# A change to a kernel

A Trainium2 kernel in raw Bass. Each change is traced through the code before it is run; then its result is given, and at the end why.

## The inputs

From the reference program:

~~~python
kernel_name = 'mk_decoder_postln_d1_seqx_r8_88a288'
~~~

The reference program's inputs, by name, type and shape:

~~~text
x: float32 [32, 64, 128]
ctx_1024: float32 [32, 64, 128]
mask_BxS2_fk1: float32 [32, 64]
L0_attn_W_aiv: float32 [128, 3072]
L0_attn_decay_bias: float32 [1024]
L0_attn_W_mix: float32 [1024, 128]
L0_attn_b_mix: float32 [128]
L0_xattn_Wp: float32 [128, 128]
L0_xattn_bp: float32 [128]
L0_ffn_routing_W: float32 [8, 128]
L0_ffn_expert_bias: float32 [8]
L0_ffn_sW1: float32 [128, 64]
L0_ffn_sb1: float32 [64]
L0_ffn_sW2: float32 [64, 128]
L0_ffn_sb2: float32 [128]
L0_ffn_rW1: float32 [8, 128, 64]
L0_ffn_rb1: float32 [8, 64]
L0_ffn_rW2: float32 [8, 64, 128]
L0_ffn_rb2: float32 [8, 128]
~~~

## The kernel

This version passes the check below. Parts that the changes do not touch are left out, as marked.

~~~python
import concourse.bass as bass
from concourse import mybir
from contextlib import ExitStack
def decoder_layer(nc, x, ctx_in, mask, w_aiv, decay_bias, w_mix, b_mix, wp, bp, routing_w,
                  expert_bias, s_w1, s_b1, s_w2, s_b2, r_w1, r_b1, r_w2, r_b2, out):
    F32, BF16, U32 = mybir.dt.float32, mybir.dt.bfloat16, mybir.dt.uint32
    ALU, ACT, AXX = mybir.AluOpType, mybir.ActivationFunctionType, mybir.AxisListType.X
    B, S, D = x.shape
    P = 128
    SEQ_T = P // S
    TILES = B * S // P
    TG = 4
    GROUPS = TILES // TG
    TOK = TG * P
    SEQ_G = TG * SEQ_T
    REC = w_mix.shape[0]
    CT = REC // P
    PAD = S + 1
    LEN = SEQ_G * PAD
    NH = 16
    DK = D // NH
    HH = NH // 2
    PAIRS = HH // 2
    UNITS = 2 * TG
    VC = DK + 1
    E, HID = r_b1.shape
    MT = E * HID // P
    EPS, TINY, CLAMP = 1e-5, 1e-10, 1e-4
    GSTART = 1.0 / TINY
    NEG = -1e9
    with ExitStack() as stack:
        def sb(name, shape, dt=F32):
            return stack.enter_context(nc.sbuf_tensor(name, shape, dt))
        def sem(name):
            return stack.enter_context(nc.semaphore(name))
# ... lines 36 to 47 left out
        NV = CT + MT + 1 + TILES
        R_B1, R_MASK = CT, CT + MT + 1
        vec_rows = sb("vec_rows", [NV, P])
        vec = sb("vec", [P, NV])
# ... lines 52 to 77 left out
        PB = 4
# ... lines 79 to 86 left out
        r2 = sb("r2", [P, TG, D])
        x2 = sb("x2", [P, TG, D])
# ... lines 89 to 98 left out
        r3 = sb("r3", [P, TG, D])
        y_out = r3
        norm_sb = {n: (sb(f"st{n}", [P, TG, 6]), sb(f"mv{n}", [P, TG, 2]),
                       sb(f"ln{n}", [P, TG]), sb(f"rstd{n}", [P, TG])) for n in (1, 2, 3)}
        bank = [stack.enter_context(nc.psum_tensor(f"bank{n}", [P, 512], F32)) for n in range(8)]
        ZA, ZI, ZV, SC, TR, PV, CB, MX = bank
        x_in = [sem(f"x_in{g}") for g in range(GROUPS)]
        ctx_in_s = [sem(f"ctx_in{g}") for g in range(GROUPS)]
        key_in = sem("key_in")
        waiv_in = [sem(f"waiv_in{n}") for n in range(4)]
        small_in = sem("small_in")
        w_in = sem("w_in")
        out_done = sem("out_done")
        ident_made = sem("ident_made")
        const_made = sem("const_made")
        pool_step = sem("pool_step")
        dve_const = sem("dve_const")
        prep_tr = sem("prep_tr")
        prep_copied = sem("prep_copied")
        xb_made = sem("xb_made")
# ... lines 119 to 126 left out
        dev_made = {n: sem(f"dev_made{n}") for n in (1, 2, 3)}
        rstd_made = {n: sem(f"rstd_made{n}") for n in (1, 2, 3)}
        xn_made = {n: sem(f"xn_made{n}") for n in (1, 2, 3)}
# ... lines 130 to 140 left out
        route_step = sem("route_step")
        sp_made, act_made, cf_made = sem("sp_made"), sem("act_made"), sem("cf_made")
        cfT_ready, cfT_made = sem("cfT_ready"), sem("cfT_made")
        cb_ready, hid_ready, silu_made, hw_made = sem("cb_ready"), sem("hid_ready"), sem("silu_made"), sem("hw_made")
        y_ready = sem("y_ready")
        w_in_act = sem("w_in_act")
        kb_made = sem("kb_made")
        pick_step = sem("pick_step")
        eps_col = sb("eps_col", [P, 1])
        PREP = ["vec", "mask", "x0", "wp", "rw", "bias"] + [f"x{g}" for g in range(1, GROUPS)] + \
               [f"c{g}" for g in range(GROUPS)]
        prep_at = lambda name: PREP.index(name) + 1
        prep_bank = lambda n: (SC, MX, TR, PV)[n % 4]
        PREP_BIAS, PREP_ALL = prep_at("bias"), len(PREP)
        PREP_X = [prep_at(f"x{g}") for g in range(GROUPS)]
        EARLY = prep_at("x0")
        SMALL = 12
        DVE_CONSTS = 13
        ROUTE = 5
        PICK = 6
        seqs = lambda buf, ct: buf[:, ct, :].rearrange("p (s k) -> p s k", k=PAD)[:, :, 1:PAD]
        flat = lambda ap: ap.rearrange("p t d -> p (t d)")
        toks = lambda ap: ap.rearrange("p (s k) -> p s k", k=S)
        tile = lambda ap, t: ap[:, t * P:(t + 1) * P]
        def head_start(engine, *sems):
            for s in sems:
                engine.sem_inc(s, 1)
        def groups(body, engine):
            body(0, None, None)
            body(1, 0, None)
            with engine.Fori(2, GROUPS) as i:
                body(i, i - 1, i - 2)
            body(None, GROUPS - 1, GROUPS - 2)
            body(None, None, GROUPS - 1)
        first = lambda g: isinstance(g, int) and g == 0
        block = stack.enter_context(nc.Block())
        @block.sync
        def _(sp):
            sp.sem_inc(out_done, 16)
            tok = lambda a: a.rearrange("(t b) s d -> (b s) t d", b=SEQ_T)
            w3 = w_aiv.rearrange("d (p c) -> d p c", p=3)
            sp.dma_start(x_nat[:, 0:TG, :], tok(x)[:, 0:TG, :]).then_inc(x_in[0], 16)
            for n in range(4):
                cols = slice(n * REC // 4, (n + 1) * REC // 4)
                sp.dma_start(waiv_sb[:, :, cols], w3[:, :, cols]).then_inc(waiv_in[n], 16)
            for g in range(1, GROUPS):
                ts = slice(g * TG, (g + 1) * TG)
                sp.dma_start(x_nat[:, ts, :], tok(x)[:, ts, :]).then_inc(x_in[g], 16)
            for g in range(GROUPS):
                ts = slice(g * TG, (g + 1) * TG)
                sp.dma_start(ctx_nat[:, ts, :], tok(ctx_in)[:, ts, :]).then_inc(ctx_in_s[g], 16)
            for half in range(2):
                sp.dma_start(ctx_key[half * S:(half + 1) * S, :, :],
                             ctx_in.rearrange("b s d -> s b d")).then_inc(key_in, 16)
            sp.dma_start(w1_sb[:, 0:E * HID].rearrange("d (e h) -> d e h", e=E),
                         r_w1.rearrange("e d h -> d e h")).then_inc(w_in, 16)
            sp.dma_start(w1_sb[:, E * HID:], s_w1).then_inc(w_in, 16)
            sp.dma_start(w2_sb[:, 0:MT, :], r_w2.rearrange("(m e) h d -> (e h) m d", e=2)).then_inc(w_in, 16)
            sp.dma_start(w2_sb[0:HID, MT, :], s_w2).then_inc(w_in, 16)
            sp.wait_ge(dve_const, 4)
            sp.dma_start(b2_sb[0:E, :], r_b2).then_inc(w_in, 16)
            sp.dma_start(b2_sb[E:E + 1, :], s_b2.rearrange("(a d) -> a d", a=1)).then_inc(w_in, 16)
            out_t = out.rearrange("(t b) s d -> (b s) t d", b=SEQ_T)
            with sp.Fori(0, GROUPS) as g:
                sp.wait_ge(xn_made[3], g * TG + TG + 1)
                sp.dma_start(out_t[:, bass.ds(g * TG, TG), :], y_out[:, :, :]).then_inc(out_done, 16)
            sp.wait_ge(out_done, 16 * GROUPS + 16)
        @block.gpsimd
        def _(pool):
            head_start(pool, v2_made)
            steps = [0]
            def step(ins):
                steps[0] += 1
                ins.then_inc(pool_step, 1)
                pool.wait_ge(pool_step, steps[0])
            step(nc.gpsimd.memset(ident[:, :], 0.0))
            nc.gpsimd.affine_select(out=ident[:, :], in_=ident[:, :], compare_op=ALU.not_equal, fill=1.0, base=0,
# ... lines 218 to 226 left out
            nc.gpsimd.affine_select(out=sel[:, :, :].rearrange("e m (b h) -> e m b h", b=2),
                                    in_=sel[:, :, :].rearrange("e m (b h) -> e m b h", b=2),
                                    compare_op=ALU.not_equal, fill=1.0, base=0,
                                    pattern=[[-2, MT], [-1, 2], [0, HID]], channel_multiplier=1).then_inc(const_made, 1)
            step(nc.gpsimd.memset(ind[:, :], 0.0))
            nc.gpsimd.affine_select(out=ind[:, :].rearrange("b (c q) -> b c q", c=SEQ_T),
                                    in_=ind[:, :].rearrange("b (c q) -> b c q", c=SEQ_T),
                                    compare_op=ALU.not_equal, fill=1.0, base=0,
                                    pattern=[[-1, SEQ_T], [0, S]], channel_multiplier=1).then_inc(const_made, 1)
            nc.gpsimd.iota(iota_i[:, :], pattern=[[0, TG], [1, E]], base=0, channel_multiplier=0).then_inc(const_made, 1)
            for n in range(TG):
                step(nc.gpsimd.memset(v2[n][:, :, :, :], 0.0))
                step(nc.gpsimd.memset(v2[n][0:S, :, :, DK:VC], 1.0))
                step(nc.gpsimd.memset(v2[n][S:P, :, :, VC + DK:2 * VC], 1.0))
            def square(g, ct):
                pool.wait_ge(a_clamped, g * CT + ct + 1)
                if not first(g):
                    pool.wait_ge(h_made, (g - 1) * CT + ct + 1)
                nc.gpsimd.tensor_tensor(seqs(q_buf, ct), seqs(a_buf, ct), seqs(a_buf, ct), ALU.mult).then_inc(a2_made, 1)
            def keys(g, t):
                if not (first(g) and t < 2):
                    pool.wait_ge(score_ready, g * UNITS + 2 * (t - 1) + 1)
                nc.gpsimd.tensor_tensor(kexp[t % 2][:, :, :],
                                        cT[:, bass.ds(g * TG + t, 1), :].to_broadcast([P, HH, P]),
                                        kmask[:, :, None].to_broadcast([P, HH, P]), ALU.mult).then_inc(kexp_made, 1)
            def values2(g, t):
                if not first(g):
                    pool.wait_ge(pv_ready, (g - 1) * UNITS + 2 * t + 2 + 1)
                pool.wait_ge(kexp_made, g * TG + t + 1)
                for half in range(2):
                    rows = slice(half * S, (half + 1) * S)
                    seq = bass.ds((g * TG + t) * SEQ_T, SEQ_T)
                    src = ctx_key[rows, seq, :].rearrange("k b (n h d) -> k b n h d", h=2, d=DK)[:, :, :, half, :]
                    nc.gpsimd.tensor_tensor(v2[t][rows, :, :, half * VC:half * VC + DK], src,
                                            mask_key[rows, seq][:, :, None, None].to_broadcast([S, SEQ_T, HH, DK]),
                                            ALU.mult).then_inc(v2_made, 1)
                    pool.wait_ge(v2_made, 2 * (g * TG + t) + half + 1 + 1)
            def iteration(gA, gB, gC):
                A, Bs = gA is not None, gB is not None
                for q in range(TG):
# ... lines 267 to 272 left out
                if first(gA):
                    for g in range(GROUPS):
                        pool.wait_ge(prep_copied, PREP_BIAS)
                        pool.wait_ge(prep_copied, PREP_X[g])
                        xg = x_nat[:, g * TG:(g + 1) * TG, :]
                        nc.gpsimd.tensor_tensor(xg, xg, bias_bc[:, None, 0:D].to_broadcast([P, TG, D]),
                                                ALU.add).then_inc(xb_made, 1)
                    pool.wait_ge(prep_copied, PREP_ALL)
                    pool.wait_ge(key_in, 32)
                if A:
                    for t in range(2):
                        keys(gA, t)
                        values2(gA, t)
            groups(iteration, pool)
        @block.tensor
        def _(pe):
            def prep(n):
                name, to = PREP[n], prep_bank(n)
                if n >= 4:
                    pe.wait_ge(prep_copied, n - 3)
                if name == "vec":
                    pe.wait_ge(small_in, 16 * SMALL)
                    pe.wait_ge(dve_const, 1)
                    last = nc.tensor.transpose(to[:, 0:NV], vec_rows[:, :], ident[0:NV, 0:NV])
                elif name == "mask":
                    last = nc.tensor.transpose(to[:, 0:B], mask_rows[:, :, :].rearrange("b c s -> b (c s)"), ident[0:B, 0:B])
                elif name == "wp":
                    last = nc.tensor.transpose(to[:, 0:D], wp_nat[:, :], ident[:, :])
                elif name == "rw":
                    last = nc.tensor.transpose(to[:, 0:E], rw_nat[:, :], ident[0:E, 0:E])
                elif name == "bias":
                    pe.wait_ge(dve_const, 7)
                    last = nc.tensor.matmul(to[:, 0:2 * D + E], ones_row[:, :], row_bias[:, :], start=True, stop=True)
                else:
                    src, came = (x_nat, x_in) if name[0] == "x" else (ctx_nat, ctx_in_s)
                    g = int(name[1:])
                    pe.wait_ge(came[g], 16)
                    for t in range(TG):
                        last = nc.tensor.transpose(tile(to, t), src[:, g * TG + t, :], ident[:, :])
                last.then_inc(prep_tr, 1)
            def project(g, ct):
                if first(g):
                    pe.wait_ge(waiv_in[ct // 2], 16)
                for p, (z, ready) in enumerate(((ZA, za_ready), (ZI, zi_ready), (ZV, zv_ready))):
                    if not (first(g) and ct == 0):
                        pe.wait_ge((a_made, i_made, iv_made)[p], g * CT + ct)
                    nc.tensor.matmul(z[:, :], waiv_sb[:, p, ct * P:(ct + 1) * P], xT[:, bass.ds(g * TOK, TOK)],
                                     start=True, stop=True).then_inc(ready, 1)
            def mix(gA, gC, ct):
                if ct == 0:
                    if first(gA):
                        pe.wait_ge(w_in_act, 16)
                    else:
                        pe.wait_ge(res_made[1], gA)
                    if gC is not None:
                        pe.wait_ge(hw_made, gC * MT + MT + 1)
                pe.wait_ge(h_made, gA * CT + ct + 1)
                states = h_buf[:, ct, :].rearrange("p (s k) -> p s k", k=PAD)[:, :, 1:PAD]
                last = nc.tensor.matmul(CB[:, :], wmix_sb[:, ct, :], states, start=(ct == 0), stop=(ct == CT - 1))
                if ct == CT - 1:
                    last.then_inc(mix_ready, 1)
# ... lines 334 to 338 left out
            def scores(g, u):
                t, half = divmod(u, 2)
                if u == 0:
                    pe.wait_ge(x1T_made, g + 1)
                if half == 0:
                    pe.wait_ge(kexp_made, g * TG + t + 1)
                if u:
                    pe.wait_ge(shifted, g * UNITS + u)
                elif not first(g):
                    pe.wait_ge(res_made[2], g)
                pe.nop(nofuse=True)
                nc.tensor.matmul(SC[:, :], ind[:, :],
                                 key_bias[:, bass.ds(g * TG + t, 1), :].to_broadcast([P, HH, S]),
                                 start=True, stop=False, skip_group_check=True)
                rows = slice(half * S, (half + 1) * S)
                for b in range(SEQ_T):
                    last = nc.tensor.matmul(SC[b * S:(b + 1) * S, :], x1T[rows, t * P + b * S:t * P + (b + 1) * S],
                                            kexp[t % 2][rows, :, b * S:(b + 1) * S],
                                            start=False, stop=True, skip_group_check=True)
                last.then_inc(score_ready, 1)
            def turn_probs(g, u):
                pe.wait_ge(exp_made, g * UNITS + u + 1)
                pe.wait_ge(pT_made, g * UNITS + u + 1)
                for p in range(PAIRS):
                    last = nc.tensor.transpose(tile(TR, p), tile(prob[u % PB], p), ident[:, :])
                last.then_inc(pT_ready, 1)
            def values(g, u):
                t, half = divmod(u, 2)
                pe.wait_ge(pT_made, g * UNITS + u + 1 + 1)
                if half == 0:
                    pe.wait_ge(v2_made, 2 * (g * TG + t + 1) + 1)
                    pe.wait_ge(attn_made, g * TG + t + 1)
                for p in range(PAIRS):
                    pair = half * PAIRS + p
                    for b in range(SEQ_T):
                        last = nc.tensor.matmul(PV[b * S:(b + 1) * S, pair * 2 * VC:(pair + 1) * 2 * VC],
                                                probT[u % 2][:, p * P + b * S:p * P + (b + 1) * S],
                                                v2[t][:, b, pair, :], start=True, stop=True)
                last.then_inc(pv_ready, 1)
# ... lines 378 to 381 left out
            def turn_attn(g):
                pe.wait_ge(attn_made, g * TG + TG + 1)
                pe.wait_ge(pT_made, g * UNITS + UNITS + 1)
                turn(TR, attn).then_inc(attnT_ready, 1)
# ... lines 386 to 392 left out
            def turn_x2(g):
                pe.wait_ge(xn_made[2], g * TG + TG + 1)
                pe.wait_ge(res_made[3], g + 1)
                turn(MX, x2).then_inc(x2T_ready, 1)
# ... lines 397 to 403 left out
            def hidden(g, m):
                width = P if m < MT else HID
                if m == 1:
                    pe.wait_ge(lg_made, g + 1)
                elif m >= 2:
                    pe.wait_ge(silu_made, g * (MT + 1) + m - 1 + 1)
                nc.tensor.matmul((MX, CB)[m % 2][0:width, :], w1_sb[:, m * P:m * P + width], x2T[:, :],
                                 start=True, stop=True).then_inc(hid_ready, 1)
# ... lines 412 to 417 left out
            def spread_cf(g, m):
                if m == 0:
                    pe.wait_ge(cfT_made, g + 1)
                else:
                    pe.wait_ge(hw_made, g * MT + m + 1)
                nc.tensor.matmul(CB[:, :], sel[:, m, :], cfT[:, :], start=True, stop=True).then_inc(cb_ready, 1)
            def experts_out(g, part):
                if part == 0:
                    pe.wait_ge(silu_made, (g + 1) * (MT + 1) + 1)
                if part >= 2:
                    pe.wait_ge(hw_made, g * MT + part)
                for t in range(TG):
                    if part == 0:
                        lhsT, rhs = tile(cfT, t), b2_sb[:, :]
                    elif part == 1:
                        lhsT, rhs = tile(hs[0:HID, MT, :], t), w2_sb[0:HID, MT, :]
                    else:
                        lhsT, rhs = tile(hw[:, part - 2, :], t), w2_sb[:, part - 2, :]
                    last = nc.tensor.matmul(tile(MX, t), lhsT, rhs, start=(part == 0 and t == 0),
                                            stop=(part == MT + 1), skip_group_check=True)
                if part == MT + 1:
                    last.then_inc(y_ready, 1)
# ... lines 440 to 546 left out
                    out_proj(gB)
                if C:
                    experts_out(gC, 5)
                if A:
                    mix(gA, gC, 1)
                    mix(gA, gC, 2)
                    mix(gA, gC, 3)
                    mix(gA, gC, 4)
                    mix(gA, gC, 5)
            head_start(pe, score_ready, pT_ready, pv_ready, attnT_ready, x1T_ready)
            pe.wait_ge(ident_made, 1)
            pe.wait_ge(small_in, 16 * SMALL)
            for n in range(EARLY):
                prep(n)
            pe.wait_ge(prep_copied, EARLY)
            groups(iteration, pe)
        @block.scalar
        def _(act):
            head_start(act, silu_made, pT_made, dev_made[1], dev_made[2], dev_made[3])
            row = lambda v: v.rearrange("(a n) -> a n", a=1)
            act.wait_ge(dve_const, 2)
            act.dma_start(vec_rows[0:CT, :], decay_bias.rearrange("(c p) -> c p", p=P)).then_inc(small_in, 16)
            act.dma_start(vec_rows[R_B1:R_B1 + MT, :], r_b1.rearrange("(m e) h -> m (e h)", e=2)).then_inc(small_in, 16)
            act.dma_start(vec_rows[R_B1 + MT:R_B1 + MT + 1, 0:HID], row(s_b1)).then_inc(small_in, 16)
            act.dma_start(vec_rows[R_MASK:NV, :], mask.rearrange("(t b) s -> t (b s)", b=SEQ_T)).then_inc(small_in, 16)
            for c in range(SEQ_T):
                act.dma_start(mask_rows[:, c, :], mask).then_inc(small_in, 16)
            act.dma_start(mask_pair[:, :, :], mask.rearrange("(t b) s -> b t s", b=SEQ_T)).then_inc(small_in, 16)
            act.dma_start(row_bias[0:1, 0:D], row(b_mix)).then_inc(small_in, 16)
            act.dma_start(row_bias[0:1, D:2 * D], row(bp)).then_inc(small_in, 16)
            act.dma_start(row_bias[0:1, 2 * D:], row(expert_bias)).then_inc(small_in, 16)
            act.dma_start(wp_nat[:, :], wp).then_inc(small_in, 16)
            act.dma_start(rw_nat[:, :], routing_w).then_inc(small_in, 16)
            act.dma_start(wmix_sb[:, :, :], w_mix.rearrange("(c p) d -> p c d", p=P)).then_inc(w_in_act, 16)
            def prep_copy(n):
                name, src = PREP[n], prep_bank(n)
                dst = {"vec": vec[:, :], "mask": mask_key[:, :], "wp": wpT[:, :], "rw": rwT[:, :], "bias": bias_bc[:, :]}.get(name)
# ... lines 584 to 588 left out
            def gates(g, ct):
                act.wait_ge(za_ready, g * CT + ct + 1)
                if not first(g):
                    act.wait_ge(h_made, (g - 1) * CT + ct + 1)
                nc.scalar.activation(seqs(a_buf, ct), toks(ZA[:, :]), ACT.Sigmoid, bias=vec[:, ct:ct + 1]).then_inc(a_made, 1)
                act.wait_ge(zi_ready, g * CT + ct + 1)
                if not first(g):
                    act.wait_ge(sig_made, (g - 1) * CT + ct + 1)
                nc.scalar.activation(iv_buf[:, ct, :], ZI[:, :], ACT.Sigmoid).then_inc(i_made, 1)
            def gate_sqrt(g, ct):
                act.wait_ge(a2_made, g * CT + ct + 1)
                nc.scalar.activation(seqs(q_buf, ct), seqs(q_buf, ct), ACT.Sqrt, bias=1.0, scale=-1.0).then_inc(s_made, 1)
            def exps(g, u):
                act.wait_ge(shifted, g * UNITS + u + 1)
                nc.scalar.activation(prob[u % PB][:, :], prob[u % PB][:, :], ACT.Exp).then_inc(exp_made, 1)
            def probs_turned(g, u):
                act.wait_ge(pT_ready, g * UNITS + u + 1 + 1)
                act.wait_ge(pv_ready, g * UNITS + max(0, u - 1) + 1)
                nc.scalar.activation(probT[u % 2][:, :], TR[:, :], ACT.Copy).then_inc(pT_made, 1)
            def deviation(n, g):
                act.wait_ge(mv_made[n], g * TG + TG)
                act.wait_ge(rstd_made[n], g + 1)
                nc.scalar.activation(norm_sb[n][2][:, :], norm_sb[n][1][:, :, 1], ACT.Sqrt,
                                     bias=eps_col[:, :]).then_inc(dev_made[n], 1)
            def mix_copied(g):
                act.wait_ge(mix_ready, g + 1)
                act.wait_ge(score_ready, g * UNITS + 1)
                nc.scalar.activation(mixT[:, :], CB[:, :], ACT.Copy).then_inc(mixT_made, 1)
            def x1_copied(g):
                act.wait_ge(x1T_ready, g + 2)
                nc.scalar.activation(x1T[:, :], TR[:, :], ACT.Copy).then_inc(x1T_made, 1)
            def attn_copied(g):
                act.wait_ge(attnT_ready, g + 2)
                nc.scalar.activation(attnT[:, :], TR[:, :], ACT.Copy).then_inc(attnT_made, 1)
            def x2_copied(g):
                act.wait_ge(x2T_ready, g + 1)
                nc.scalar.activation(x2T[:, :], MX[:, :], ACT.Copy).then_inc(x2T_made, 1)
            def route_exp(g):
                act.wait_ge(nabs_made, g + 1)
                nc.scalar.activation(rt[1][:, :, :], rt[0][:, :, :], ACT.Exp).then_inc(expl_made, 1)
            def route_ln(g):
                act.wait_ge(route_step, g * ROUTE + 1)
                nc.scalar.activation(rt[3][:, :, :], rt[2][:, :, :], ACT.Ln).then_inc(ln1p_made, 1)
            def route_sqrt(g):
                act.wait_ge(sp_made, g + 1)
                nc.scalar.activation(rt[9][:, :, :], rt[8][:, :, :], ACT.Sqrt).then_inc(act_made, 1)
            def combine_copied(g):
                act.wait_ge(cfT_ready, g + 1)
                nc.scalar.activation(cfT[0:E + 1, :], CB[0:E + 1, :], ACT.Copy).then_inc(cfT_made, 1)
# ... lines 638 to 716 left out
                    gate_sqrt(gA, 7)
                if first(gA):
                    for n in range(EARLY, len(PREP)):
                        prep_copy(n)
                if Bs:
                    attn_copied(gB)
                    deviation(2, gB)
                if C:
                    deviation(3, gC)
            def silu(g, m):
                width = P if m < MT else HID
                act.wait_ge(hid_ready, g * (MT + 1) + m + 1)
                nc.scalar.activation(hs[0:width, m, :], (MX, CB)[m % 2][0:width, :], ACT.Silu,
                                     bias=vec[0:width, R_B1 + m:R_B1 + m + 1]).then_inc(silu_made, 1)
            for n in range(EARLY):
                prep_copy(n)
            act.wait_ge(prep_copied, EARLY)
            act.wait_ge(dve_const, DVE_CONSTS)
            groups(iteration, act)
        @block.vector
        def _(dve):
            head_start(dve, attn_made, hw_made, res_made[3], rstd_made[1], rstd_made[2], rstd_made[3], xn_made[1], xn_made[2], xn_made[3])
            nc.vector.memset(vec_rows[:, :], 0.0).then_inc(dve_const, 1)
            nc.vector.memset(row_bias[:, :], 0.0).then_inc(dve_const, 1)
            nc.vector.memset(ones_row[:, :], 0.0).then_inc(dve_const, 1)
            nc.vector.memset(b2_sb[:, :], 0.0).then_inc(dve_const, 1)
            nc.vector.memset(key_bias[:, :, :], 0.0).then_inc(dve_const, 1)
            nc.vector.memset(cfT[:, :], 0.0).then_inc(dve_const, 1)
            dve.wait_ge(dve_const, 3)
            nc.vector.memset(ones_row[0:1, :], 1.0).then_inc(dve_const, 1)
            nc.vector.memset(eps_col[:, :], EPS).then_inc(dve_const, 1)
            nc.vector.memset(cf[:, :, E:], 1.0).then_inc(dve_const, 1)
            pads = lambda buf: buf.rearrange("p (s k) -> p s k", k=PAD)[:, :, 0]
            nc.vector.memset(restart[:, :], 0.0).then_inc(dve_const, 1)
            nc.vector.memset(a_buf[:, :, :].rearrange("p c (s k) -> p (c s) k", k=PAD)[:, :, 0], 0.0).then_inc(dve_const, 1)
            nc.vector.memset(q_buf[:, :, :].rearrange("p c (s k) -> p (c s) k", k=PAD)[:, :, 0], 0.0).then_inc(dve_const, 1)
            dve.wait_ge(dve_const, 10)
            nc.vector.memset(pads(restart[:, :]), GSTART).then_inc(dve_const, 1)
            dve.wait_ge(small_in, 16 * SMALL)
            nc.vector.tensor_scalar(key_bias[0:SEQ_T, :, :], mask_pair[:, :, :], 0.0, NEG, ALU.is_equal, ALU.mult).then_inc(kb_made, 1)
            dve.wait_ge(const_made, 3)
            nc.vector.tensor_copy(flat(iota_f[:, :, :]), iota_i[:, :]).then_inc(kb_made, 1)
            dve.wait_ge(dve_const, DVE_CONSTS)
            dve.wait_ge(kb_made, 2)
            def clamp_gate(g, ct):
                dve.wait_ge(a_made, g * CT + ct + 1)
                nc.vector.tensor_scalar(seqs(a_buf, ct), seqs(a_buf, ct), TINY, 1.0, ALU.max, ALU.min).then_inc(a_clamped, 1)
                dve.wait_ge(i_made, g * CT + ct + 1)
                dve.wait_ge(zv_ready, g * CT + ct + 1)
                nc.vector.tensor_tensor(iv_buf[:, ct, :], ZV[:, :], iv_buf[:, ct, :], ALU.mult).then_inc(iv_made, 1)
            def scan_decay(g, ct):
                dve.wait_ge(a_clamped, g * CT + ct + 1)
                if not first(g) and ct == 0:
                    dve.wait_ge(mix_ready, g)
                nc.vector.tensor_tensor_scan(h_buf[:, ct, :], a_buf[:, ct, :], restart[:, :], 0.0,
                                             ALU.mult, ALU.add).then_inc(g_made, 1)
            def scan_state(g, ct):
                at = g * CT + ct + 1
                dve.wait_ge(s_made, at)
                dve.wait_ge(iv_made, at)
                nc.vector.scalar_tensor_tensor(seqs(q_buf, ct), seqs(q_buf, ct), CLAMP, toks(iv_buf[:, ct, :]),
                                               ALU.max, ALU.mult).then_inc(sig_made, 1)
                dve.wait_ge(sig_made, at)
                dve.wait_ge(g_made, at)
                nc.vector.scalar_tensor_tensor(q_buf[:, ct, :], h_buf[:, ct, :], 1.0, q_buf[:, ct, :],
                                               ALU.min, ALU.mult).then_inc(u_made, 1)
                dve.wait_ge(u_made, at)
                nc.vector.tensor_tensor_scan(h_buf[:, ct, :], a_buf[:, ct, :], q_buf[:, ct, :], 0.0,
                                             ALU.mult, ALU.add).then_inc(h_made, 1)
            def shift(g, u):
                s3 = lambda a: a.rearrange("p (h k) -> p h k", k=S)
                dve.wait_ge(score_ready, g * UNITS + u + 1 + 1)
                nc.vector.tensor_reduce(smax[:, u % 2, :], s3(SC[:, :]), AXX, ALU.max).then_inc(max_made, 1)
                dve.wait_ge(max_made, g * UNITS + u + 1)
                dve.wait_ge(pT_ready, g * UNITS + max(0, u - PB + 1) + 1)
                nc.vector.tensor_tensor(s3(prob[u % PB][:, :]), s3(SC[:, :]),
                                        smax[:, u % 2, :].unsqueeze(2).to_broadcast([P, HH, S]),
                                        ALU.subtract).then_inc(shifted, 1)
            def attend(g, t):
                pv = PV[:, 0:NH * VC].rearrange("p (h c) -> p h c", c=VC)
                dve.wait_ge(pv_ready, g * UNITS + 2 * t + 2 + 1)
                nc.vector.reciprocal(rden[:, t % 2, :], pv[:, :, DK]).then_inc(rden_made, 1)
                dve.wait_ge(rden_made, g * TG + t + 1)
                dve.wait_ge(maskq_made, g + 1)
                nc.vector.tensor_scalar(rdenm[:, t % 2, :], rden[:, t % 2, :], mask_q[:, t:t + 1], None,
                                        ALU.mult).then_inc(rdenm_made, 1)
                dve.wait_ge(rdenm_made, g * TG + t + 1)
                if t == 0:
                    dve.wait_ge(attnT_ready, g + 1)
                nc.vector.tensor_tensor(attn[:, t, :].rearrange("p (h c) -> p h c", c=DK), pv[:, :, 0:DK],
                                        rdenm[:, t % 2, :].unsqueeze(2).to_broadcast([P, NH, DK]),
                                        ALU.mult).then_inc(attn_made, 1)
            def stats(n, g, r):
                st, mv, ln, rs = norm_sb[n]
                dve.wait_ge(res_made[n], g + (2 if n == 3 else 1))
                for t in range(TG):
                    nc.vector.bn_stats(st[:, t, :], r[:, t, :]).then_inc(st_made[n], 1)
                dve.wait_ge(dev_made[n], g + 1)
                for t in range(TG):
                    dve.wait_ge(st_made[n], g * TG + t + 1)
                    dve.nop(nofuse=True)
                    nc.vector.bn_aggr(mv[:, t, :], st[:, t, :]).then_inc(mv_made[n], 1)
            def normalise(n, g, r, xn):
                st, mv, ln, rs = norm_sb[n]
                dve.wait_ge(dev_made[n], g + 2)
                nc.vector.reciprocal(rs[:, :], ln[:, :]).then_inc(rstd_made[n], 1)
                dve.wait_ge(rstd_made[n], g + 2)
                for t in range(TG):
                    nc.vector.tensor_scalar(xn[:, t, :], r[:, t, :], mv[:, t, 0:1], rs[:, t:t + 1],
                                            ALU.subtract, ALU.mult).then_inc(xn_made[n], 1)
            def residual1(g):
                dve.wait_ge(mix_turned, g + 1)
                dve.wait_ge(x1T_ready, g + 1)
                dve.wait_ge(xb_made, g + 1)
                nc.vector.tensor_tensor(flat(r1[:, :, :]), CB[:, :],
                                        x_nat[:, bass.ds(g * TG, TG), :].rearrange("p t d -> p (t d)"),
                                        ALU.add).then_inc(res_made[1], 1)
                stats(1, g, r1)
            def norm1(g):
                normalise(1, g, r1, x1)
            def residual2(g):
                dve.wait_ge(wp_ready, g + 1)
                if not first(g):
# ... lines 840 to 844 left out
                stats(2, g, r2)
            def route_logits(g):
                dve.wait_ge(lg_ready, g + 1)
                nc.vector.tensor_tensor(lg[:, :, :], CB[:, 0:TG * E].rearrange("p (t e) -> p t e", e=E),
                                        bias_bc[:, None, 2 * D:].to_broadcast([P, TG, E]), ALU.add).then_inc(lg_made, 1)
                dve.wait_ge(lg_made, g + 1)
                nc.vector.scalar_tensor_tensor(rt[0][:, :, :], lg[:, :, :], -1.0, lg[:, :, :], ALU.mult, ALU.min).then_inc(nabs_made, 1)
                for t in range(TG):
                    nc.vector.max(top[:, t, :], lg[:, t, :]).then_inc(top_made, 1)
                for t in range(TG):
                    dve.wait_ge(top_made, g * TG + t + 1)
                    dve.nop(nofuse=True)
                    nc.vector.max_index(top_i[:, t, :], top[:, t, :], lg[:, t, :]).then_inc(topi_made, 1)
                dve.wait_ge(topi_made, g * TG + TG)
                nc.vector.tensor_copy(top_f[:, :, :], top_i[:, :, :]).then_inc(topf_made, 1)
            e, u, dlt, dg, rc = rt[1], rt[2], rt[4], rt[5], rt[6]
            def route_log(g):
                step = lambda n: dve.wait_ge(route_step, g * ROUTE + n)
                dve.wait_ge(expl_made, g + 1)
                nc.vector.tensor_scalar(u[:, :, :], e[:, :, :], 1.0, None, ALU.add).then_inc(route_step, 1)
                step(1)
                nc.vector.tensor_scalar(dlt[:, :, :], u[:, :, :], 1.0, None, ALU.subtract).then_inc(route_step, 1)
                nc.vector.tensor_scalar(rt[11][:, :, :], u[:, :, :], 1.0, None, ALU.is_equal).then_inc(route_step, 1)
                step(2)
                nc.vector.tensor_scalar(dg[:, :, :], dlt[:, :, :], 1e-30, None, ALU.max).then_inc(route_step, 1)
                step(4)
                nc.vector.reciprocal(rc[:, :, :], dg[:, :, :]).then_inc(route_step, 1)
                dve.wait_ge(topf_made, g + 1)
                pick = lambda n: top_f[:, :, n:n + 1].to_broadcast([P, TG, E])
# ... lines 874 to 876 left out
                nc.vector.tensor_tensor(rt[10][:, :, :], rt[10][:, :, :], rt[7][:, :, :], ALU.add).then_inc(pick_step, 1)
            def route_softplus(g):
                dve.wait_ge(ln1p_made, g + 1)
                dve.wait_ge(route_step, g * ROUTE + 5)
                nc.vector.tensor_tensor(rt[3][:, :, :], rt[3][:, :, :], rc[:, :, :], ALU.mult).then_inc(pick_step, 1)
                dve.wait_ge(pick_step, g * PICK + 4)
                nc.vector.tensor_tensor(rt[3][:, :, :], rt[3][:, :, :], rt[11][:, :, :], ALU.add).then_inc(pick_step, 1)
                dve.wait_ge(pick_step, g * PICK + 5)
                nc.vector.tensor_tensor(rt[3][:, :, :], rt[3][:, :, :], e[:, :, :], ALU.mult).then_inc(pick_step, 1)
                dve.wait_ge(pick_step, g * PICK + 6)
                nc.vector.scalar_tensor_tensor(rt[8][:, :, :], lg[:, :, :], 0.0, rt[3][:, :, :], ALU.max, ALU.add).then_inc(sp_made, 1)
            def route_combine(g):
                dve.wait_ge(act_made, g + 1)
                nc.vector.tensor_tensor(cf[:, :, 0:E], rt[9][:, :, :], rt[10][:, :, :], ALU.mult).then_inc(cf_made, 1)
            def weigh(g, m):
                dve.wait_ge(cb_ready, g * MT + m + 1)
                dve.wait_ge(silu_made, g * (MT + 1) + m + 1 + 1)
                nc.vector.tensor_tensor(hw[:, m, :], CB[:, :], hs[:, m, :], ALU.mult).then_inc(hw_made, 1)
            def residual3(g):
                dve.wait_ge(y_ready, g + 1)
                dve.wait_ge(out_done, 16 * g + 16)
                nc.vector.tensor_tensor(flat(r3[:, :, :]), MX[:, :], flat(x2[:, :, :]), ALU.add).then_inc(res_made[3], 1)
                stats(3, g, r3)
            def norm3(g):
                normalise(3, g, r3, y_out)
            def query_mask(g):
                dve.wait_ge(prep_copied, PREP_ALL)
                nc.vector.tensor_copy(mask_q[:, :], vec[:, bass.ds(R_MASK + g * TG, TG)]).then_inc(maskq_made, 1)
            def iteration(gA, gB, gC):
                A, Bs, C = gA is not None, gB is not None, gC is not None
                if C:
                    normalise(2, gC, r2, x2)
                if A:
                    clamp_gate(gA, 0)
                if Bs:
                    residual1(gB)
                if A:
                    clamp_gate(gA, 1)
                if Bs:
                    norm1(gB)
                    query_mask(gB)
                if C:
                    route_logits(gC)
                if A:
                    clamp_gate(gA, 2)
                    scan_decay(gA, 0)
                    scan_decay(gA, 1)
                if Bs:
                    shift(gB, 0)
                if A:
# ... lines 927 to 986 left out
                if Bs:
                    residual2(gB)
                if A:
                    scan_state(gA, 6)
                if C:
                    residual3(gC)
                if A:
                    scan_state(gA, 7)
                if C:
                    norm3(gC)
            groups(iteration, dve)
_INS = ['x', 'ctx_1024', 'mask_BxS2_fk1', 'L0_attn_W_aiv', 'L0_attn_decay_bias', 'L0_attn_W_mix',
        'L0_attn_b_mix', 'L0_xattn_Wp', 'L0_xattn_bp', 'L0_ffn_routing_W', 'L0_ffn_expert_bias',
        'L0_ffn_sW1', 'L0_ffn_sb1', 'L0_ffn_sW2', 'L0_ffn_sb2', 'L0_ffn_rW1', 'L0_ffn_rb1',
        'L0_ffn_rW2', 'L0_ffn_rb2']
_OUTS = [((32, 64, 128), 'float32')]
def kernel(**inputs):
    import numpy as _np
    import concourse.bacc as _bacc
    from concourse import mybir as _mybir
# ... lines 1007 to 1009 left out
    for name in _INS:
        a = _np.ascontiguousarray(inputs[name])
        arrays[f"in_{name}_dram"] = a
        args.append(nc.dram_tensor(f"in_{name}_dram", a.shape, _mybir.dt.from_np(a.dtype), kind="ExternalInput").ap())
    for i, (shape, dtype) in enumerate(_OUTS):
        dt = _mybir.dt.from_np(_np.dtype(dtype))
        args.append(nc.dram_tensor(f"out_{i}_dram", shape, dt, kind="ExternalOutput").ap())
# ... lines 1017 to 1020 left out
~~~

## The check

Each version is built for the chip and then run in the instruction-level simulator with its race detector on. The run must end, and the outputs must be finite and agree with the reference within bounds. A version can fail by a data race, a semaphore race, a deadlock, NaN or inf, wrong values, a read of memory that it has not written, or a refusal by the build. The simulator fills memory that was never written with NaN and refuses most reads of bytes that still belong to an earlier tile.

## Change 1, to the kernel above

~~~diff
--- before.py
+++ after.py
@@ -106,7 +106,7 @@
         ctx_in_s = [sem(f"ctx_in{g}") for g in range(GROUPS)]
         key_in = sem("key_in")
         waiv_in = [sem(f"waiv_in{n}") for n in range(4)]
-        small_in = sem("small_in")
+        vec_in, small_in = sem("vec_in"), sem("small_in")
         w_in = sem("w_in")
         out_done = sem("out_done")
         ident_made = sem("ident_made")
@@ -147,14 +147,14 @@
         kb_made = sem("kb_made")
         pick_step = sem("pick_step")
         eps_col = sb("eps_col", [P, 1])
-        PREP = ["vec", "mask", "x0", "wp", "rw", "bias"] + [f"x{g}" for g in range(1, GROUPS)] + \
+        PREP = ["x0", "vec", "mask", "wp", "rw", "bias"] + [f"x{g}" for g in range(1, GROUPS)] + \
                [f"c{g}" for g in range(GROUPS)]
         prep_at = lambda name: PREP.index(name) + 1
         prep_bank = lambda n: (SC, MX, TR, PV)[n % 4]
         PREP_BIAS, PREP_ALL = prep_at("bias"), len(PREP)
         PREP_X = [prep_at(f"x{g}") for g in range(GROUPS)]
-        EARLY = prep_at("x0")
-        SMALL = 12
+        EARLY = prep_at("vec")
+        SMALL = 8
         DVE_CONSTS = 13
         ROUTE = 5
         PICK = 6
@@ -165,13 +165,13 @@
         def head_start(engine, *sems):
             for s in sems:
                 engine.sem_inc(s, 1)
-        def groups(body, engine):
+        def groups(body, drain, engine):
             body(0, None, None)
             body(1, 0, None)
             with engine.Fori(2, GROUPS) as i:
                 body(i, i - 1, i - 2)
-            body(None, GROUPS - 1, GROUPS - 2)
-            body(None, None, GROUPS - 1)
+            drain(GROUPS - 1, GROUPS - 2)
+            drain(None, GROUPS - 1)
         first = lambda g: isinstance(g, int) and g == 0
         block = stack.enter_context(nc.Block())
         @block.sync
@@ -243,6 +243,12 @@
                 if not first(g):
                     pool.wait_ge(h_made, (g - 1) * CT + ct + 1)
                 nc.gpsimd.tensor_tensor(seqs(q_buf, ct), seqs(a_buf, ct), seqs(a_buf, ct), ALU.mult).then_inc(a2_made, 1)
+            def norm3(g):
+                pool.wait_ge(rstd_made[3], g + 2)
+                mv, rs = norm_sb[3][1], norm_sb[3][3]
+                for t in range(TG):
+                    nc.gpsimd.tensor_scalar(r3[:, t, :], r3[:, t, :], mv[:, t, 0:1], rs[:, t:t + 1],
+                                            ALU.subtract, ALU.mult).then_inc(xn_made[3], 1)
             def keys(g, t):
                 if not (first(g) and t < 2):
                     pool.wait_ge(score_ready, g * UNITS + 2 * (t - 1) + 1)
@@ -283,15 +289,25 @@
                     for t in range(2):
                         keys(gA, t)
                         values2(gA, t)
-            groups(iteration, pool)
+                if gC is not None:
+                    norm3(gC)
+            def drain(gB, gC):
+                if gB is not None:
+                    for t in (2, 3):
+                        keys(gB, t)
+                        values2(gB, t)
+                norm3(gC)
+            groups(iteration, drain, pool)
         @block.tensor
         def _(pe):
             def prep(n):
                 name, to = PREP[n], prep_bank(n)
                 if n >= 4:
                     pe.wait_ge(prep_copied, n - 3)
+                if n == EARLY:
+                    pe.wait_ge(small_in, 16 * SMALL)
                 if name == "vec":
-                    pe.wait_ge(small_in, 16 * SMALL)
+                    pe.wait_ge(vec_in, 16 * 4)
                     pe.wait_ge(dve_const, 1)
                     last = nc.tensor.transpose(to[:, 0:NV], vec_rows[:, :], ident[0:NV, 0:NV])
                 elif name == "mask":
@@ -553,24 +569,100 @@
                     mix(gA, gC, 3)
                     mix(gA, gC, 4)
                     mix(gA, gC, 5)
+            def drain(gB, gC):
+                Bs, C = gB is not None, gC is not None
+                if C:
+                    turn_x2(gC)
+                if Bs:
+                    mix(gB, None, 6)
+                    mix(gB, None, 7)
+                    turn_mix(gB)
+                if C:
+                    logits(gB, gC)
+                    hidden(gC, 0)
+                    hidden(gC, 1)
+                if Bs:
+                    turn_x1(gB)
+                    scores(gB, 0)
+                if C:
+                    hidden(gC, 2)
+                if Bs:
+                    scores(gB, 1)
+                if C:
+                    hidden(gC, 3)
+                if Bs:
+                    scores(gB, 2)
+                if C:
+                    hidden(gC, 4)
+                if Bs:
+                    scores(gB, 3)
+                    turn_probs(gB, 0)
+                    scores(gB, 4)
+                    turn_probs(gB, 1)
+                    values(gB, 0)
+                if C:
+                    turn_cf(gC)
+                if Bs:
+                    scores(gB, 5)
+                    turn_probs(gB, 2)
+                    values(gB, 1)
+                if C:
+                    spread_cf(gC, 0)
+                    experts_out(gC, 0)
+                if Bs:
+                    turn_probs(gB, 3)
+                if C:
+                    spread_cf(gC, 1)
+                if Bs:
+                    values(gB, 2)
+                    scores(gB, 6)
+                if C:
+                    experts_out(gC, 1)
+                if Bs:
+                    values(gB, 3)
+                if C:
+                    spread_cf(gC, 2)
+                    experts_out(gC, 2)
+                if Bs:
+                    scores(gB, 7)
+                if C:
+                    spread_cf(gC, 3)
+                    experts_out(gC, 3)
+                if Bs:
+                    turn_probs(gB, 4)
+                    values(gB, 4)
+                    turn_probs(gB, 5)
+                if C:
+                    experts_out(gC, 4)
+                if Bs:
+                    values(gB, 5)
+                    turn_probs(gB, 6)
+                    values(gB, 6)
+                if C:
+                    experts_out(gC, 5)
+                if Bs:
+                    turn_probs(gB, 7)
+                    values(gB, 7)
+                    turn_attn(gB)
+                    out_proj(gB)
             head_start(pe, score_ready, pT_ready, pv_ready, attnT_ready, x1T_ready)
             pe.wait_ge(ident_made, 1)
-            pe.wait_ge(small_in, 16 * SMALL)
             for n in range(EARLY):
                 prep(n)
             pe.wait_ge(prep_copied, EARLY)
-            groups(iteration, pe)
+            groups(iteration, drain, pe)
         @block.scalar
         def _(act):
             head_start(act, silu_made, pT_made, dev_made[1], dev_made[2], dev_made[3])
             row = lambda v: v.rearrange("(a n) -> a n", a=1)
-            act.wait_ge(dve_const, 2)
-            act.dma_start(vec_rows[0:CT, :], decay_bias.rearrange("(c p) -> c p", p=P)).then_inc(small_in, 16)
-            act.dma_start(vec_rows[R_B1:R_B1 + MT, :], r_b1.rearrange("(m e) h -> m (e h)", e=2)).then_inc(small_in, 16)
-            act.dma_start(vec_rows[R_B1 + MT:R_B1 + MT + 1, 0:HID], row(s_b1)).then_inc(small_in, 16)
-            act.dma_start(vec_rows[R_MASK:NV, :], mask.rearrange("(t b) s -> t (b s)", b=SEQ_T)).then_inc(small_in, 16)
+            act.wait_ge(dve_const, 1)
+            act.dma_start(vec_rows[0:CT, :], decay_bias.rearrange("(c p) -> c p", p=P)).then_inc(vec_in, 16)
+            act.dma_start(vec_rows[R_B1:R_B1 + MT, :], r_b1.rearrange("(m e) h -> m (e h)", e=2)).then_inc(vec_in, 16)
+            act.dma_start(vec_rows[R_B1 + MT:R_B1 + MT + 1, 0:HID], row(s_b1)).then_inc(vec_in, 16)
+            act.dma_start(vec_rows[R_MASK:NV, :], mask.rearrange("(t b) s -> t (b s)", b=SEQ_T)).then_inc(vec_in, 16)
             for c in range(SEQ_T):
                 act.dma_start(mask_rows[:, c, :], mask).then_inc(small_in, 16)
+            act.wait_ge(dve_const, 2)
             act.dma_start(mask_pair[:, :, :], mask.rearrange("(t b) s -> b t s", b=SEQ_T)).then_inc(small_in, 16)
             act.dma_start(row_bias[0:1, 0:D], row(b_mix)).then_inc(small_in, 16)
             act.dma_start(row_bias[0:1, D:2 * D], row(bp)).then_inc(small_in, 16)
@@ -723,6 +815,58 @@
                     deviation(2, gB)
                 if C:
                     deviation(3, gC)
+            def drain(gB, gC):
+                Bs, C = gB is not None, gC is not None
+                if C:
+                    x2_copied(gC)
+                if Bs:
+                    mix_copied(gB)
+                    deviation(1, gB)
+                if C:
+                    silu(gC, 0)
+                if Bs:
+                    x1_copied(gB)
+                if C:
+                    silu(gC, 1)
+                    silu(gC, 2)
+                    silu(gC, 3)
+                    silu(gC, 4)
+                if Bs:
+                    nc.scalar.preload_act_table_set("natural_log_exp_and_others")
+                if C:
+                    nc.scalar.preload_act_table_set("natural_log_exp_and_others")
+                    route_exp(gC)
+                if Bs:
+                    exps(gB, 0)
+                if C:
+                    route_ln(gC)
+                if Bs:
+                    exps(gB, 1)
+                    exps(gB, 2)
+                    exps(gB, 3)
+                    probs_turned(gB, 0)
+                    probs_turned(gB, 1)
+                if C:
+                    route_sqrt(gC)
+                if Bs:
+                    probs_turned(gB, 2)
+                    probs_turned(gB, 3)
+                if C:
+                    combine_copied(gC)
+                if Bs:
+                    nc.scalar.preload_act_table_set("natural_log_exp_and_others")
+                    exps(gB, 4)
+                    exps(gB, 5)
+                    exps(gB, 6)
+                    exps(gB, 7)
+                    probs_turned(gB, 4)
+                    probs_turned(gB, 5)
+                    probs_turned(gB, 6)
+                    probs_turned(gB, 7)
+                    attn_copied(gB)
+                    deviation(2, gB)
+                if C:
+                    deviation(3, gC)
             def silu(g, m):
                 width = P if m < MT else HID
                 act.wait_ge(hid_ready, g * (MT + 1) + m + 1)
@@ -731,8 +875,7 @@
             for n in range(EARLY):
                 prep_copy(n)
             act.wait_ge(prep_copied, EARLY)
-            act.wait_ge(dve_const, DVE_CONSTS)
-            groups(iteration, act)
+            groups(iteration, drain, act)
         @block.vector
         def _(dve):
             head_start(dve, attn_made, hw_made, res_made[3], rstd_made[1], rstd_made[2], rstd_made[3], xn_made[1], xn_made[2], xn_made[3])
@@ -812,14 +955,21 @@
                 for t in range(TG):
                     nc.vector.bn_stats(st[:, t, :], r[:, t, :]).then_inc(st_made[n], 1)
                 dve.wait_ge(dev_made[n], g + 1)
+                if n == 3:
+                    dve.wait_ge(xn_made[3], g * TG + 1)
                 for t in range(TG):
                     dve.wait_ge(st_made[n], g * TG + t + 1)
                     dve.nop(nofuse=True)
                     nc.vector.bn_aggr(mv[:, t, :], st[:, t, :]).then_inc(mv_made[n], 1)
+            def inverse(n, g):
+                st, mv, ln, rs = norm_sb[n]
+                dve.wait_ge(dev_made[n], g + 2)
+                if n == 3 and not first(g):
+                    dve.wait_ge(xn_made[3], g * TG + 1)
+                nc.vector.reciprocal(rs[:, :], ln[:, :]).then_inc(rstd_made[n], 1)
             def normalise(n, g, r, xn):
                 st, mv, ln, rs = norm_sb[n]
-                dve.wait_ge(dev_made[n], g + 2)
-                nc.vector.reciprocal(rs[:, :], ln[:, :]).then_inc(rstd_made[n], 1)
+                inverse(n, g)
                 dve.wait_ge(rstd_made[n], g + 2)
                 for t in range(TG):
                     nc.vector.tensor_scalar(xn[:, t, :], r[:, t, :], mv[:, t, 0:1], rs[:, t:t + 1],
@@ -897,8 +1047,6 @@
                 dve.wait_ge(out_done, 16 * g + 16)
                 nc.vector.tensor_tensor(flat(r3[:, :, :]), MX[:, :], flat(x2[:, :, :]), ALU.add).then_inc(res_made[3], 1)
                 stats(3, g, r3)
-            def norm3(g):
-                normalise(3, g, r3, y_out)
             def query_mask(g):
                 dve.wait_ge(prep_copied, PREP_ALL)
                 nc.vector.tensor_copy(mask_q[:, :], vec[:, bass.ds(R_MASK + g * TG, TG)]).then_inc(maskq_made, 1)
@@ -910,11 +1058,10 @@
                     clamp_gate(gA, 0)
                 if Bs:
                     residual1(gB)
-                if A:
-                    clamp_gate(gA, 1)
-                if Bs:
                     norm1(gB)
                     query_mask(gB)
+                if A:
+                    clamp_gate(gA, 1)
                 if C:
                     route_logits(gC)
                 if A:
@@ -993,8 +1140,58 @@
                 if A:
                     scan_state(gA, 7)
                 if C:
-                    norm3(gC)
-            groups(iteration, dve)
+                    inverse(3, gC)
+            def drain(gB, gC):
+                Bs, C = gB is not None, gC is not None
+                if C:
+                    normalise(2, gC, r2, x2)
+                if Bs:
+                    residual1(gB)
+                    norm1(gB)
+                    query_mask(gB)
+                if C:
+                    route_logits(gC)
+                if Bs:
+                    shift(gB, 0)
+                    shift(gB, 1)
+                if C:
+                    route_log(gC)
+                if Bs:
+                    shift(gB, 2)
+                if C:
+                    route_softplus(gC)
+                if Bs:
+                    shift(gB, 3)
+                    shift(gB, 4)
+                if C:
+                    route_combine(gC)
+                if Bs:
+                    shift(gB, 5)
+                if C:
+                    weigh(gC, 0)
+                if Bs:
+                    attend(gB, 0)
+                if C:
+                    weigh(gC, 1)
+                if Bs:
+                    shift(gB, 6)
+                if C:
+                    weigh(gC, 2)
+                if Bs:
+                    attend(gB, 1)
+                    shift(gB, 7)
+                if C:
+                    weigh(gC, 3)
+                if Bs:
+                    attend(gB, 2)
+                if C:
+                    residual3(gC)
+                if Bs:
+                    attend(gB, 3)
+                    residual2(gB)
+                if C:
+                    inverse(3, gC)
+            groups(iteration, drain, dve)
 _INS = ['x', 'ctx_1024', 'mask_BxS2_fk1', 'L0_attn_W_aiv', 'L0_attn_decay_bias', 'L0_attn_W_mix',
         'L0_attn_b_mix', 'L0_xattn_Wp', 'L0_xattn_bp', 'L0_ffn_routing_W', 'L0_ffn_expert_bias',
         'L0_ffn_sW1', 'L0_ffn_sb1', 'L0_ffn_sW2', 'L0_ffn_sb2', 'L0_ffn_rW1', 'L0_ffn_rb1',
~~~

### Trace

**Step 1. Hunks in order.**
- Semaphores: `vec_in` is split from `small_in`.
- `PREP` becomes x0, vec, mask, wp, rw, bias, and so on. `EARLY` becomes 2, `SMALL` 8. The prep banks of the first three entries move.
- `groups` takes `drain` for its last two calls.
- Pool gains `norm3` (r3, mv, rs, `xn_made[3]`), called after `values2`, and a `drain`.
- PE: the `small_in` wait moves to `n == EARLY`, "vec" waits `vec_in`, and there is a new `drain` (MX, CB, SC, TR, PV).
- ACT: DMAs re-split with `dve_const` waits 1 then 2, a new `drain`, and the `DVE_CONSTS` wait removed.
- DVE: `inverse` split off, extra `xn_made[3]` waits, `norm3` removed, `norm1`/`query_mask` before `clamp_gate(gA, 1)`, new `drain`.

**Step 2. Do the split counts agree?** `vec_in` receives four DMAs, and PE waits `16 * 4`. `small_in` receives SEQ_T = 2 `mask_rows`, 1 `mask_pair`, 3 `row_bias`, `wp_nat` and `rw_nat`. That is 8, equal to `SMALL`. Each wait takes the full total, so no partial DMA increment can meet it.

`vec_rows` DMAs follow `act.wait_ge(dve_const, 1)`, the first memset. `row_bias` DMAs follow value 2, the second. `mask_rows` has no memset. Counts and order hold.

**Step 3. PREP order and banks.** x0 uses SC, vec MX, mask TR, wp PV, rw SC. rw has n=4 and waits `prep_copied` 1, which frees SC. `PREP_BIAS` stays 6 and `PREP_X[0]` becomes 1. Pool's bias add waits for both, so x_nat has been transposed before it is changed in place. The early set holds x0 and vec, which are what `project` and `gates` need. mask is read by `values2` only after `PREP_ALL`. The body of `prep_copy` is partly left out.

**Step 4. ACT without the `DVE_CONSTS` wait: is eps_col, cfT or a_buf touched too early?** `deviation` waits `mv_made`, which DVE raises after its own `dve.wait_ge(dve_const, DVE_CONSTS)`, so eps_col is written. `combine_copied` waits `cfT_ready`, which follows work of group 0 on DVE through `act_made` and `cf_made`; `turn_cf` is left out. `gates` writes columns 1 to S of each record of a_buf, while the memset writes column 0: disjoint bytes.

**Step 5. norm3 on Pool: are r3, mv and rs ordered?** Pool waits `rstd_made[3]` at g+2, that is head start 1 plus the reciprocals of groups 0..g. That reciprocal waits `dev_made[3]`, which waits `mv_made`, which follows `bn_stats` of r3. So r3, mv and rs are complete, and `bn_stats` has read r3 before Pool overwrites it.

The head start of `xn_made[3]` comes from DVE and the rest from Pool. Pool's increments follow a DVE wait later than that head start. Sync's `g * TG + TG + 1` is therefore 5, 9, 13, 17, met only when all tiles are done.

For reuse, `bn_aggr` and `inverse` wait `xn_made[3]` at `g * TG + 1`, all Pool reads of earlier groups. r3 is guarded by `out_done`. All operands are SBUF fp32 on the same partitions, so within `norm3` neither PSUM nor another Q7 core's partitions enter.

**Step 6. DVE reorder.** `norm1(gB)` now precedes `clamp_gate(gA, 1)`. `project(gA, 2)` needs `iv_made` from that clamp. Whether PE or ACT reaches a wait for it before `deviation(1, gB)` is decided in the left-out part of `iteration`, so it is not judged.

**Step 7. First drain, `drain(3, 2)` (GROUPS = 4, UNITS = 8), opening part.** PE: turn_x2(2), mix 6 and 7, turn_mix, logits, hidden 0 and 1. `mix_copied(3)` needs `score_ready` 25 = 1 + 24, satisfied. `hidden(2, 1)` waits `lg_made`, raised by DVE after norm1(3). norm1(3) needs ACT's `deviation(1, 3)`, placed right after `mix_copied`. No cycle appears here.

scores 0 to 3 alternate with hidden 2 to 4. DVE does shift 0 and 1, then route_log(2), which needs `route_exp` after silu 4. hidden 4 needs scores 2, hence shift 1 only. That closes.

scores 4 needs `kexp_made` 15: Pool's drain `keys(3, 2)` waits `score_ready` 27 = 1 + 24 + 2, available. shift 4 needs `pT_ready` 26 = 1 + 24 + 1, given by turn_probs 0.

**Step 8. First drain, middle: do the PE and ACT lists interlock?** PE's list from there on is:

- `turn_probs(gB, 1)`, `values(gB, 0)`, `turn_cf(gC)`
- `scores(gB, 5)`, `turn_probs(gB, 2)`, `values(gB, 1)`
- `spread_cf(gC, 0)`, `experts_out(gC, 0)`
- `turn_probs(gB, 3)`

ACT's list is `probs_turned(gB, 0)`, `probs_turned(gB, 1)`, `route_sqrt(gC)`, `probs_turned(gB, 2)`, `probs_turned(gB, 3)`, `combine_copied(gC)`.

`spread_cf(2, 0)` executes `pe.wait_ge(cfT_made, g + 1)`, so it needs 3. `cfT_made` is in no `head_start`. Its only printed increment is in `combine_copied`. Groups 0 and 1 have given 2, so the third comes from `combine_copied(2)`.

On ACT's in-order stream `combine_copied(2)` stands after `probs_turned(3, 3)`. That one executes `act.wait_ge(pT_ready, g * UNITS + u + 1 + 1)` = 24 + 3 + 2 = 29.

`pT_ready` starts at 1 (PE head start), gains 24 from groups 0 to 2, and gains one per `turn_probs` of group 3. When PE stands at `spread_cf(2, 0)` it has run turn_probs 0, 1 and 2: 1 + 24 + 3 = 28. The 29th is `turn_probs(3, 3)`, written after `spread_cf(2, 0)`.

**Step 9. Could anything break that cycle?** The sequencer's wait blocks its stream. The LDWEIGHTS pull-ahead in the Trainium skill's TensorE page leaves matmuls in program order, so `turn_probs(3, 3)`, a transpose, cannot pass. Both functions are printed in full, and both calls are taken because Bs and C are both true (gB = 3, gC = 2). No printed line on DVE, Pool or sync increments `pT_ready` or `cfT_made`. So PE waits for ACT and ACT for PE, for ever.

**Step 10. Remaining places.** After the stall DVE stops at `weigh(2, 0)`, which waits `cb_ready`. Sync stops with two groups stored, short of its `out_done` wait of 80. The second drain, `drain(None, 3)`, has no turn_probs calls and would not show this cycle, but it is never reached.

**Step 11. Weighing.** The cycle in the first drain occurs on every schedule. The left-out iteration order after the DVE reorder could matter only in the same direction. Step 5's Pool normalisation appears ordered. The forecast is a hang in `drain(3, 2)`, with PE at `spread_cf(2, 0)` and ACT at `probs_turned(3, 3)`.

Verdict before the run: it deadlocks (chance of passing: 3 in 100).

### Result

The version deadlocked.

~~~text
DeadlockException: Deadlock detected!
simulate(): machine quiescent with 33 timeline(s) still parked — deadlock:
  core 0 I-1510: parked on SemWait { wait: SyncWait { sync_type: semaphore, id: 191, ant_name: Some("cfT_made"), wait_mode: sem_ge_imm, wait_value: Some(3), wait_reg: None }, receive_overhead_ns: 29 }
  core 0 I-2202: parked on SemWait { wait: SyncWait { sync_type: semaphore, id: 166, ant_name: Some("pT_ready"), wait_mode: sem_ge_imm, wait_value: Some(29), wait_reg: None }, receive_overhead_ns: 4 }
  core 0 I-3216: parked on SemWait { wait: SyncWait { sync_type: semaphore, id: 192, ant_name: Some("cb_ready"), wait_mode: sem_ge_imm, wait_value: Some(9), wait_reg: None }, receive_overhead_ns: 11 }
  core 0 I-3423: parked on SemWait { wait: SyncWait { sync_type: semaphore, id: 157, ant_name: Some("xn_made3"), wait_mode: sem_ge_reg, wait_value: None, wait_reg: Some("SP_tmp_81") }, receive_overhead_ns: 0 }
  core 0 I-526: parked on SemWait { wait: SyncWait { sync_type: semaphore, id: 154, ant_name: Some("rstd_made3"), wait_mode: sem_ge_imm, wait_value: Some(4), wait_reg: None }, receive_overhead_ns: 35 }
[cut]
~~~

## Trying a fix

Step 8 found this fault: in `drain(3, 2)`, I-1510, `cfT_made` at 3, is PE's `spread_cf(2, 0)`, and I-2202, `pT_ready` at 29, is ACT's `probs_turned(3, 3)`. PE must issue `turn_probs(gB, 3)` before that `spread_cf`; the other printed timelines wait behind this pair.

~~~diff
--- before.py
+++ after.py
@@ -607,10 +607,8 @@
                     turn_probs(gB, 2)
                     values(gB, 1)
+                    turn_probs(gB, 3)
                 if C:
                     spread_cf(gC, 0)
                     experts_out(gC, 0)
-                if Bs:
-                    turn_probs(gB, 3)
-                if C:
                     spread_cf(gC, 1)
                 if Bs:
~~~

The moved `turn_probs(3, 3)` needs `pT_made` 28, given by `probs_turned` 0 to 2, and `values(3, 1)` already supplies `pv_ready` 27 for `probs_turned(3, 3)`. ACT can then raise `cfT_made` to 3. The later printed waits of both drains close when recounted, and bank TR stays guarded. The risk is a race or stall in left-out helpers such as `out_proj`, or in the Pool normalisation, that the deadlock hid; it seems small. Chance of passing: 88 in 100.

The patched version passed the check.

The run confirms that moving `turn_probs(gB, 3)` ends the deadlock and that both drains finish without a reported race; the patched version was not run on a chip. The patch cures the fault and keeps every part of the change. The try's "PE must issue" is too strong: moving `combine_copied(gC)` ahead of `probs_turned(gB, 3)` on ACT would also break the cycle. Its risk about left-out helpers did not show.

## Why change 1 failed

Each engine runs its stream in order, and a semaphore wait blocks all that is written after it. Two streams that each wait for an increment written behind the other's wait, and that nothing else can give, never end; this follows from the order of the printed calls. Before the change the last two calls of `groups` went through `iteration`, whose order at these calls is left out and passed the check.

A chip would hang too (not run): the Trainium skill's hang-debugging page lists an unsatisfiable set of semaphore waits as a cause.

The trace in hindsight. Steps 8 and 9 decided it, and both hold. Step 10's stall of DVE at `weigh(2, 0)` agrees with the message's `cb_ready` wait.

Step 6 rested on left-out parts of `iteration` and was not judged. The failing run reached `drain(3, 2)`, so the DVE reorder did not hang the earlier groups; the patched version keeps it. Step 5 called Pool's `norm3` ordered, and the patched version passed with `norm3` as the change wrote it. Steps 3 and 4 met left-out `prep_copy` and `turn_cf` lines, and said so.

To carry over. When a change writes or reorders per-engine sequences, pair each wait in one engine's list with the call on another engine that supplies the count. Then check that this call does not stand behind a wait whose own supplier is written after the first wait. Such a cycle can also run over more than two engines.
